# A change to a kernel

A Trainium2 kernel in Tile for eight cores. Each change is traced through the code before it is run; then its result is given, and at the end why.

## The inputs

From the reference program:

~~~python
kernel_name = 'mk_xattn_ffn_d1_seqx_r4_bf0003'
~~~

The reference program's inputs, by name, type and shape, before any split over the cores:

~~~text
x: bfloat16 [32, 112, 256]
ctx_768: bfloat16 [32, 375, 192]
L0_xattn_Wq: bfloat16 [256, 512]
L0_xattn_Wk: bfloat16 [192, 512]
L0_xattn_Wv: bfloat16 [192, 512]
L0_xattn_Wout: bfloat16 [512, 256]
L0_xattn_bout: bfloat16 [256]
L0_ffn_Wr: bfloat16 [256, 8]
L0_ffn_rb: bfloat16 [8]
L0_ffn_W1: bfloat16 [8, 256, 512]
L0_ffn_W2: bfloat16 [8, 512, 256]
L0_ffn_W3: bfloat16 [8, 256, 512]
L0_ffn_Ws1: bfloat16 [256, 512]
L0_ffn_Ws2: bfloat16 [512, 256]
L0_ffn_Ws3: bfloat16 [256, 512]
~~~

## The kernel

This version passes the check below.

~~~python
import concourse.bass as bass
import concourse.tile as tile
from concourse import mybir
from concourse import replica_groups as rg
from concourse import dve_ops
from concourse.masks import make_identity, make_upper_triangular
BF = mybir.dt.bfloat16
F32 = mybir.dt.float32
HF = mybir.dt.float16
ACT = mybir.ActivationFunctionType
ALU = mybir.AluOpType
AX = mybir.AxisListType
NB, T, D, S, C, H, DH = 4, 112, 256, 375, 192, 8, 64
J = 125
TOK = NB * T
E, HID = 8, 512
HT = 2 * T
BIG = 3.0e38
NMIN = 32
ETS = mybir.EngineType
GENG = [ETS.PE, ETS.Activation, ETS.DVE, ETS.Pool]
SHARD = ("core_a", "core_b", "hbm")
def input_shard_spec():
    return {"x": (SHARD, None, None), "ctx_768": (SHARD, None, None)}
def kernel(tc, ins, outs):
    nc = tc.nc
    x_in, ctx_in = ins["x"], ins["ctx_768"]
    out = outs[0]
    with tc.sbuf_pool(name="const", bufs=1) as cp, tc.sbuf_pool(name="work", bufs=3) as wp:
        x = cp.tile([T, NB, D], BF, name="x")
        ctx = cp.tile([J, NB, 3, C], BF, name="ctx")
        wq = cp.tile([128, 2, 512], BF, name="wq")
        wk = cp.tile([96, 2, 512], BF, name="wk")
        wv = cp.tile([96, 2, 512], BF, name="wv")
        wo = cp.tile([128, 4, D], BF, name="wo")
        cr = ctx_in[:, :, :].rearrange("b (p r) c -> p b r c", r=3)
        nc.sync.dma_start(out=ctx[:, 0:1], in_=cr[:, 0:1])
        nc.scalar.dma_start(out=x[:], in_=x_in[:, :, :].rearrange("b t d -> t b d"))
        nc.sync.dma_start(out=wk[:], in_=ins["L0_xattn_Wk"][:, :].rearrange("(k p) n -> p k n", p=96))
        nc.scalar.dma_start(out=wq[:], in_=ins["L0_xattn_Wq"][:, :].rearrange("(k p) n -> p k n", p=128))
        nc.sync.dma_start(out=wv[:], in_=ins["L0_xattn_Wv"][:, :].rearrange("(k p) n -> p k n", p=96))
        nc.sync.dma_start(out=ctx[:, 1:4], in_=cr[:, 1:4])
        bout = cp.tile([T, D], BF, name="bout")
        rb = cp.tile([T, E], BF, name="rb")
        wr = cp.tile([128, 2, E], BF, name="wr")
        nc.sync.dma_start(out=bout[:], in_=ins["L0_xattn_bout"][:].unsqueeze(0).to_broadcast([T, D]))
        nc.sync.dma_start(out=rb[:], in_=ins["L0_ffn_rb"][:].unsqueeze(0).to_broadcast([T, E]))
        nc.sync.dma_start(out=wr[:], in_=ins["L0_ffn_Wr"][:, :].rearrange("(k p) n -> p k n", p=128))
        nc.sync.dma_start(out=wo[:], in_=ins["L0_xattn_Wout"][:, :].rearrange("(k p) n -> p k n", p=128))
        ident = cp.tile([128, 128], BF, name="ident")
        w1 = cp.tile([128, 9, 2, HID], BF, name="w1")
        w3 = cp.tile([128, 9, 2, HID], BF, name="w3")
        w2 = cp.tile([128, 9, 4, D], BF, name="w2")
        nc.sync.dma_start(out=w1[:, 8], in_=ins["L0_ffn_Ws1"][:, :].rearrange("(k p) n -> p k n", p=128))
        nc.sync.dma_start(out=w3[:, 8], in_=ins["L0_ffn_Ws3"][:, :].rearrange("(k p) n -> p k n", p=128))
        nc.sync.dma_start(out=w2[:, 8], in_=ins["L0_ffn_Ws2"][:, :].rearrange("(k p) n -> p k n", p=128))
        for e in range(E):
            nc.sync.dma_start(out=w1[:, e], in_=ins["L0_ffn_W1"][e, :, :].rearrange("(k p) n -> p k n", p=128))
            nc.sync.dma_start(out=w3[:, e], in_=ins["L0_ffn_W3"][e, :, :].rearrange("(k p) n -> p k n", p=128))
            nc.sync.dma_start(out=w2[:, e], in_=ins["L0_ffn_W2"][e, :, :].rearrange("(k p) n -> p k n", p=128))
        idh = cp.tile([128, 128], HF, name="idh")
        mhalf = cp.tile([T, NB], F32, name="mhalf")
        qT = cp.tile([128, 4, TOK], HF, name="qT")
        kT = cp.tile([128, 4, NB, S], HF, name="kT")
        v = cp.tile([J, NB, 3, H, DH + 1], HF, name="v")
        ctxT = cp.tile([96, NB, 2, 3, J], BF, name="ctxT")
        xb = cp.tile([T, NB, D], F32, name="xb")
        oT = cp.tile([128, NB, 4, T], HF, name="oT")
        x1 = cp.tile([T, NB, D], F32, name="x1")
        xnT = cp.tile([128, 2, TOK], HF, name="xnT")
        x2T = cp.tile([128, 2, TOK], HF, name="x2T")
        mv = cp.tile([T, 2, NB, 2], F32, name="mv")
        rz = cp.tile([T, NB, 2, 4], F32, name="rz")
        rs = cp.tile([T, 2, NB], F32, name="rs")
        def ln_stats(src, i, b):
            st = wp.tile([T, 6], F32, name="bnst")
            nc.vector.bn_stats(out=st[:], in_=src)
            nc.vector.bn_aggr(out=mv[:, i, b, :], in_=st[:])
        def ln_rstd(i, lo, hi):
            nc.vector.tensor_scalar(out=rs[:, i, lo:hi], in0=mv[:, i, lo:hi, 1], scalar1=1e-5, scalar2=None, op0=ALU.add)
            nc.gpsimd.tensor_tensor(out=rs[:, i, lo:hi], in0=rs[:, i, lo:hi], in1=mhalf[:, 0:hi - lo], op=ALU.pow)
        def ln_apply(dst, src, i, b):
            nc.vector.tensor_scalar(out=dst, in0=src, scalar1=mv[:, i, b, 0:1], scalar2=rs[:, i, b:b + 1], op0=ALU.subtract, op1=ALU.mult)
        xn = cp.tile([T, NB, D], HF, name="xn")
        x2 = cp.tile([128, NB, D], HF, name="x2")
        yT = [cp.tile([128, 2, 704], BF, name=f"yT{i}") for i in range(2)]
        mine = cp.tile([T, NB, D], BF, name="mine")
        every = cp.tile([T, NB, 8, D], BF, name="every")
        orr = out[:, :, :].rearrange("(r b) t d -> t b r d", r=8)
        zz = cp.tile([128, 512], BF, name="zz")
        lt = cp.tile([T, T], BF, name="lt")
        ones = cp.tile([T, 128], BF, name="ones")
        iota1 = cp.tile([128, 256], BF, name="iota1")
        iota8 = cp.tile([T, E], F32, name="iota8")
        slots = cp.tile([T, 2 * HT], HF, name="slots")
        exs = [cp.tile([J, 3, 2, 4, 128], BF, name=f"ex{i}") for i in range(2)]
        class Half:
            pass
        ybuf = [cp.tile([128, 2, 256], BF, name=f"ye{i}") for i in range(5)]
        hs = []
        for i in range(2):
            q = Half()
            q.i, q.b0, q.t0 = i, 2 * i, i * HT
            q.rkm = cp.tile([128, 2, E], F32, name=f"rkm{i}")
            q.ns, q.offv = {}, {}
            q.sp = [nc.tensor.shape_register(i * E + e) for e in range(E)]
            q.sa = [nc.scalar.shape_register(i * E + e) for e in range(E)]
            q.sv = [nc.vector.shape_register(i * E + e) for e in range(E)]
            q.sw = [nc.vector.shape_register(16 + i * E + e) for e in range(E)]
            hs.append(q)
        A, B = hs
        with tc.psum_pool(name="ps", bufs=4) as pp:
            def consts():
                for t in exs:
                    nc.gpsimd.memset(t[:, :, :, :, T:128], 0.0)
                nc.gpsimd.memset(v[:, :, :, :, DH:DH + 1], 1.0)
                nc.gpsimd.tensor_tensor(out=xb[:], in0=x[:], in1=bout[:].unsqueeze(1).to_broadcast([T, NB, D]), op=ALU.add)
                nc.gpsimd.memset(x2[96:128], 0.0)
                nc.gpsimd.memset(ones[:], 1.0)
                make_upper_triangular(nc, lt[:], val=1.0, diag=False)
                nc.gpsimd.iota(iota1[:], pattern=[[1, 256]], base=1, channel_multiplier=0, allow_small_or_imprecise_dtypes=True)
                nc.gpsimd.iota(iota8[:], pattern=[[1, E]], base=0, channel_multiplier=0, allow_small_or_imprecise_dtypes=True)
                nc.gpsimd.iota(slots[:], pattern=[[1, 2 * HT]], base=0, channel_multiplier=0, allow_small_or_imprecise_dtypes=True)
                for q in hs:
                    nc.gpsimd.memset(q.rkm[:], 0.0)
                for t in ybuf:
                    nc.gpsimd.memset(t[:], 0.0)
            def load_ctx(b, eng="v"):
                pt = pp.tile([96, 2, 3, 128], BF, name="mm")
                for r in range(3):
                    for k in range(2):
                        nc.tensor.transpose(pt[:, k, r, 0:J], ctx[:, b, r, k * 96:(k + 1) * 96], ident[:J, :J])
                (nc.scalar.copy if eng == "a" else nc.vector.tensor_copy)(out=ctxT[:, b], in_=pt[:, :, :, 0:J])
            def kproj(b, m, eng):
                pk = pp.tile([128, S], F32, name="mm")
                for k in range(2):
                    nc.tensor.matmul(pk[:], wk[:, k, m * 128:(m + 1) * 128], ctxT[:, b, k].rearrange("p r j -> p (r j)"), start=k == 0, stop=k == 1)
                if eng == "a":
                    nc.scalar.copy(out=kT[:, m, b, :], in_=pk[:])
                else:
                    nc.vector.tensor_copy(out=kT[:, m, b, :], in_=pk[:])
            def vproj(b, r, eng):
                pv = pp.tile([J, 512], F32, name="mm")
                for k in range(2):
                    nc.tensor.matmul(pv[:], ctxT[:, b, k, r, :], wv[:, k, :], start=k == 0, stop=k == 1)
                src = pv[:].rearrange("p (h d) -> p h d", h=H)
                if eng == "a":
                    nc.scalar.copy(out=v[:, b, r, :, 0:DH], in_=src)
                else:
                    nc.vector.tensor_copy(out=v[:, b, r, :, 0:DH], in_=src)
            def qtrans(h):
                pt = pp.tile([128, 2, HT], HF, name="mm")
                for b in range(2):
                    for k in range(2):
                        nc.tensor.transpose(pt[:, k, b * T:(b + 1) * T], xn[:, 2 * h + b, k * 128:(k + 1) * 128], idh[:T, :T])
                nc.vector.tensor_copy(out=xnT[:, :, h * HT:(h + 1) * HT], in_=pt[:])
            def qproj(h, m, eng):
                hs_ = slice(h * HT, (h + 1) * HT)
                pq = pp.tile([128, HT], F32, name="mm")
                for k in range(2):
                    nc.tensor.matmul(pq[:], wq[:, k, m * 128:(m + 1) * 128], xnT[:, k, hs_], start=k == 0, stop=k == 1)
                (nc.scalar.copy if eng == "a" else nc.vector.tensor_copy)(out=qT[:, m, hs_], in_=pq[:])
            def scores(b, r):
                ex = exs[b % 2]
                if 1:
                    s = pp.tile([J, 2, 512], F32, name="s", bufs=2)
                    for m in range(4):
                        for g in range(2):
                            nc.tensor.matmul(s[:, g, m * T:(m + 1) * T], kT[g * 64:(g + 1) * 64, m, b, r * J:(r + 1) * J],
                                             qT[g * 64:(g + 1) * 64, m, b * T:(b + 1) * T], start=True, stop=True)
                    nc.scalar.activation(out=ex[:, r, :, :, 0:T], in_=s[:, :, 0:4 * T].rearrange("p g (m t) -> p g m t", m=4), func=ACT.Exp, scale=0.125)
            def av(b):
                ex = exs[b % 2]
                pos_[b] = []
                for g in range(2):
                    po = pp.tile([128, 4, 128], F32, name="mm")
                    for m in range(4):
                        for r in range(3):
                            nc.tensor.matmul(po[:, m, 0:DH + 1], ex[:, r, g, m, :], v[:, b, r, 2 * m + g, :], start=r == 0, stop=r == 2)
                    pos_[b].append(po)
            def norm(b):
                o = wp.tile([T, 4, 2, DH], HF, name="o", bufs=2)
                for g, po in enumerate(pos_[b]):
                    nc.vector.reciprocal(out=rz[:, b, g], in_=po[0:T, :, DH])
                for g, po in enumerate(pos_[b]):
                    nc.vector.tensor_tensor(out=o[:, :, g], in0=po[0:T, :, 0:DH], in1=rz[:, b, g].unsqueeze(2).to_broadcast([T, 4, DH]), op=ALU.mult)
                os_[b] = o
            def otrans(b, eng="v"):
                pt = pp.tile([128, 4, T], HF, name="mm")
                for m in range(4):
                    nc.tensor.transpose(pt[:, m, :], os_[b][:, m].rearrange("p g d -> p (g d)"), idh[:T, :T])
                (nc.scalar.copy if eng == "a" else nc.vector.tensor_copy)(out=oT[:, b], in_=pt[:])
            os_, pos_ = {}, {}
            def oproj(b):
                px = pp.tile([T, D], F32, name="mm")
                for m in range(4):
                    nc.tensor.matmul(px[:], oT[:, b, m, :], wo[:, m, :], start=m == 0, stop=m == 3)
                nc.vector.tensor_tensor(out=x1[:, b, :], in0=px[:], in1=xb[:, b, :], op=ALU.add)
            def stats2(b, fill=iter(())):
                st = wp.tile([T, 6], F32, name="bnst")
                nc.vector.bn_stats(out=st[:], in_=x1[:, b, :])
                next(fill, None)
                nc.vector.bn_aggr(out=mv[:, 1, b, :], in_=st[:])
                next(fill, None)
                ln_rstd(1, b, b + 1)
                for _ in fill:
                    pass
            def ln2(b):
                ln_apply(x2[0:T, b, :], x1[:, b, :], 1, b)
            def x2t(b, eng="v"):
                pt = pp.tile([128, 2, T], HF, name="mm")
                for k in range(2):
                    nc.tensor.transpose(pt[:, k, :], x2[0:T, b, k * 128:(k + 1) * 128], idh[:T, :T])
                (nc.scalar.copy if eng == "a" else nc.vector.tensor_copy)(out=x2T[:, :, b * T:(b + 1) * T], in_=pt[:])
            def ptile(shape, dt=F32):
                return pp.tile(shape, dt, name="mm")
            def safe1(q):
                z = rz[:, q.b0:q.b0 + 2].rearrange("p b g m -> p (b g m)")
                q.cok = wp.tile([T, 2, 16], BF, name="cok", bufs=1)
                nc.gpsimd.tensor_scalar(out=q.cok[:, 0], in0=z, scalar1=1e-30, scalar2=None, op0=ALU.is_ge)
                nc.gpsimd.tensor_scalar(out=q.cok[:, 1], in0=z, scalar1=1e20, scalar2=None, op0=ALU.is_le)
            def safe2(q):
                pc = ptile([1, 32])
                nc.tensor.matmul(pc[:], ones[:, 0:1], q.cok[:].rearrange("p k z -> p (k z)"), start=True, stop=True)
                q.cnt = wp.tile([1, 1], mybir.dt.int32, name="cnt")
                with nc.allow_low_precision(reason="a count up to 3584"):
                    nc.vector.tensor_reduce(out=q.cnt[:], in_=pc[:], axis=AX.X, op=ALU.add)
            def guard(q):
                _, vals = nc.values_load_multi_w_load_instructions(q.cnt[:], engines=GENG, min_val=0, max_val=32 * T,
                                                                   skip_runtime_bounds_check_because="a sum of 32 x 112 zeros and ones")
                with tc.If(vals[0] < 32 * T, preferred_fallthrough_block=False):
                    for b in (q.b0, q.b0 + 1):
                        exact(b)
                    if q.i:
                        w = wp.tile([1, 1], F32, name="f")
                        nc.scalar.activation(out=w[:], in_=x1[0:1, 0, 0:1], func=ACT.Silu)
            def exact(b):
                p, pn = (mine[:, 2 * i:2 * i + 2, :].rearrange("p b d -> p (b d)")[:, 0:S] for i in range(2))
                pT = yT[1][0:J, 0, 0:3 * T].rearrange("p (r t) -> p r t", r=3)
                of = yT[1][:, 1, 0:4 * T].rearrange("p (m t) -> p m t", m=4)
                for m in range(4):
                    for g in range(2):
                        gs = slice(g * 64, (g + 1) * 64)
                        ps = ptile([T, S])
                        nc.tensor.matmul(ps[:], qT[gs, m, b * T:(b + 1) * T], kT[gs, m, b, :], start=True, stop=True)
                        f = wp.tile([T, 4], F32, name="f")
                        nc.vector.tensor_reduce(out=f[:, 0:1], in_=ps[:], axis=AX.X, op=ALU.max)
                        nc.vector.tensor_scalar(out=f[:, 1:2], in0=f[:, 0:1], scalar1=-0.125, scalar2=None, op0=ALU.mult)
                        nc.scalar.activation(out=p, in_=ps[:], func=ACT.Exp, bias=f[:, 1:2], scale=0.125, accum_out=f[:, 2:3])
                        nc.vector.reciprocal(out=f[:, 3:4], in_=f[:, 2:3])
                        nc.vector.tensor_scalar(out=pn, in0=p, scalar1=f[:, 3:4], scalar2=None, op0=ALU.mult)
                        pt = ptile([J, 3, T], BF)
                        for r in range(3):
                            nc.tensor.transpose(pt[:, r], pn[:, r * J:(r + 1) * J], ident[:T, :T])
                        nc.scalar.copy(out=pT, in_=pt[:])
                        po = ptile([64, T])
                        for r in range(3):
                            nc.tensor.matmul(po[:], v[:, b, r, 2 * m + g, 0:DH], pT[:, r], start=r == 0, stop=r == 2)
                        nc.scalar.copy(out=of[gs, m], in_=po[:])
                px = ptile([T, D])
                for m in range(4):
                    nc.tensor.matmul(px[:], of[:, m], wo[:, m, :], start=m == 0, stop=m == 3)
                nc.vector.tensor_tensor(out=x1[:, b, :], in0=px[:], in1=xb[:, b, :], op=ALU.add)
                stats2(b)
                ln2(b)
                x2t(b)
            def route1(q):
                q.pl = ptile([T, 2, E])
                for b in range(2):
                    for k in range(2):
                        nc.tensor.matmul(q.pl[:, b, :], x2T[:, k, q.t0 + b * T:q.t0 + (b + 1) * T], wr[:, k, :], start=k == 0, stop=k == 1)
                sel = wp.tile([T, 2, E], F32, name="sel")
                lg = wp.tile([T, 2, E], F32, name="lg", bufs=1)
                yield
                nc.vector.scalar_tensor_tensor(out=sel[:], in0=q.pl[:], scalar=0.0625, in1=rb[:].unsqueeze(1).to_broadcast([T, 2, E]), op0=ALU.mult, op1=ALU.add)
                yield
                nc.scalar.copy(out=lg[:], in_=q.pl[:])
                mx = wp.tile([T, 2, 8], F32, name="mx")
                ix = wp.tile([T, 2, 8], mybir.dt.uint32, name="ix")
                yield
                for b in range(2):
                    nc.vector.max(out=mx[:, b], in_=sel[:, b])
                yield
                for b in range(2):
                    nc.vector.max_index(out=ix[:, b], in_max=mx[:, b], in_values=sel[:, b])
                yield
                idx = wp.tile([T, 2, 2], F32, name="idx")
                nc.vector.tensor_copy(out=idx[:].rearrange("p k b -> p b k"), in_=ix[:, :, 0:2])
                yield
                G = wp.tile([T, 2, 4, E], BF, name="G")
                q.G = G
                i8 = iota8[:].unsqueeze(1).to_broadcast([T, 4, E])
                ib = idx[:].rearrange("p k b -> p (k b)").unsqueeze(2).to_broadcast([T, 4, E])
                nc.vector.tensor_tensor(out=G[:, 0], in0=i8, in1=ib, op=ALU.is_equal)
                nc.vector.tensor_tensor(out=G[:, 1], in0=i8, in1=ib, op=ALU.is_gt)
                yield
                q.M = wp.tile([T, 2, 2, E], BF, name="M")
                nc.vector.tensor_tensor(out=q.M[:], in0=G[:, :, 0:2], in1=G[:, :, 2:4], op=ALU.add)
                df = wp.tile([T, 2, E], F32, name="df")
                t2 = wp.tile([T, 2, E], F32, name="t2")
                dl = q.dl = wp.tile([T, 2], F32, name="dl")
                nc.vector.tensor_tensor(out=df[:], in0=G[:, 0, 0:2], in1=G[:, 0, 2:4], op=ALU.subtract)
                yield
                nc.vector.tensor_tensor(out=t2[:], in0=df[:], in1=lg[:], op=ALU.mult)
                yield
                nc.vector.tensor_reduce(out=dl[:], in_=t2[:], axis=AX.X, op=ALU.add)
            def route2(q):
                M = q.M
                rk = ptile([128, 4, 2 * E])
                q.rk = rk
                cn = rk[:, 2, :].rearrange("p (s e) -> p s e", s=2)
                for b in range(2):
                    nc.tensor.matmul(cn, ones[:], M[:, :, b, :], start=b == 0, stop=b == 1)
                nc.tensor.matmul(rk[0:T, 0, 0:E], lt[:], M[:, 0, 0, :], start=True, stop=True)
                nc.tensor.matmul(rk[0:T, 0, E:2 * E], lt[:], M[:, 0, 1, :], start=True, stop=False)
                nc.tensor.matmul(rk[0:T, 0, E:2 * E], ones[:, 0:T], M[:, 0, 0, :], start=False, stop=True)
                yield
                ci = wp.tile([1, 2, E], mybir.dt.int32, name="ci")
                nc.vector.tensor_scalar(out=ci[:, 0], in0=rk[0:1, 2, 0:E], scalar1=float(NMIN), scalar2=None, op0=ALU.max)
                nc.vector.tensor_copy(out=ci[:, 1], in_=rk[0:1, 2, E:2 * E])
                q.ci = ci
                yield
                nc.vector.scalar_tensor_tensor(out=q.rkm[0:T], in0=rk[0:T, 0, :].rearrange("p (b e) -> p b e", b=2), scalar=1.0, in1=M[:, 0], op0=ALU.add, op1=ALU.mult)
                q.pos = wp.tile([T, 2, E], F32, name="pos")
                offc = wp.tile([T, E], F32, name="offc")
                nc.vector.tensor_copy(out=offc[:], in_=rk[0:T, 2, E:2 * E])
                yield
                nc.vector.tensor_tensor(out=q.pos[:], in0=rk[0:T, 0, :].rearrange("p (b e) -> p b e", b=2), in1=offc[:].unsqueeze(1).to_broadcast([T, 2, E]), op=ALU.add)
            def route3(q):
                th = wp.tile([T, 2], F32, name="th")
                nc.scalar.activation(out=th[:], in_=q.dl[:], func=ACT.Tanh, scale=0.03125)
                q.w = wp.tile([T, 2, 2], F32, name="w")
                for k, sg in ((0, 1.0), (1, -1.0)):
                    nc.gpsimd.tensor_scalar(out=q.w[:, k], in0=th[:], scalar1=sg, scalar2=1.0, op0=ALU.mult, op1=ALU.add)
            def late_regs(q):
                _, v4 = nc.values_load_multi_w_load_instructions(q.ci[:, 1, 4:8], engines=[ETS.DVE], min_val=0, max_val=2 * HT,
                                                                 skip_runtime_bounds_check_because="a prefix sum of counts of 448 slots")
                q.offv = {4 + i: v4[i] for i in range(1, 4)}
            def regs(q, engs):
                why = "a count of tokens, at least NMIN, or a prefix sum of counts of 448 slots"
                for e in engs:
                    if e == ETS.Pool:
                        _, q.off = nc.values_load_multi_w_load_instructions(q.ci[:, 1], engines=[e], min_val=0, max_val=2 * HT, skip_runtime_bounds_check_because=why)
                    else:
                        _, q.ns[e] = nc.values_load_multi_w_load_instructions(q.ci[:, 0], engines=[e], min_val=NMIN, max_val=HT, skip_runtime_bounds_check_because=why)
            def shapes(q, h, engs):
                r = slice(h, h + 4)
                for e in engs:
                    ns = q.ns[e][r]
                    if e == ETS.PE:
                        nc.tensor.move_shape(q.sp[r], [[(1, n)] for n in ns])
                    elif e == ETS.DVE:
                        nc.vector.move_shape(q.sv[r], [[(1, n)] for n in ns])
                        nc.vector.move_shape(q.sw[r], [[(1, n), (256, 2)] for n in ns])
                    else:
                        nc.scalar.move_shape(q.sa[r], [[(1, n), (256, 2)] for n in ns])
            def places(q):
                pk = wp.tile([T, 2, 2, E], F32, name="pk")
                nc.vector.tensor_tensor(out=pk[:], in0=q.G[:, 0].rearrange("p (k b) e -> p k b e", k=2),
                                        in1=q.pos[:].unsqueeze(1).to_broadcast([T, 2, 2, E]), op=ALU.mult)
                pkr = wp.tile([T, 2, 2], F32, name="pkr")
                nc.vector.tensor_reduce(out=pkr[:].rearrange("p k b -> p (k b)"), in_=pk[:].rearrange("p k b e -> p (k b) e"), axis=AX.X, op=ALU.add)
                yield
                oh = wp.tile([T, 2, 2, 2 * HT], HF, name="oh", bufs=2)
                q.PT = wp.tile([T, 4, HT], HF, name="PT", bufs=2)
                for b in range(2):
                    for k in range(2):
                        nc.vector.tensor_scalar(out=oh[:, b, k], in0=slots[:], scalar1=pkr[:, k, b:b + 1], scalar2=q.w[:, k, b:b + 1], op0=ALU.is_equal, op1=ALU.mult)
                        yield
                for h in range(2):
                    pr = ptile([T, 2, HT])
                    for c in range(2):
                        for b in range(2):
                            for k in range(2):
                                nc.tensor.matmul(pr[:, c, b * T:(b + 1) * T], oh[:, b, k, (2 * h + c) * T:(2 * h + c + 1) * T], idh[0:T, 0:T], start=k == 0, stop=k == 1)
                    (nc.vector.tensor_copy if q.i else nc.scalar.copy)(out=q.PT[:, 2 * h:2 * h + 2], in_=pr[:, :, :])
                    yield
            def shared_up(q, pr, defer=False, pool=False):
                if pr == 0:
                    q.hTs = wp.tile([128, 4, 256], BF, name="hTs", bufs=2)
                hT = q.hTs
                if 1:
                    pt = pp.tile([128, 2, 2, 256], F32, name="s", bufs=2)
                    for i, w in ((0, w3), (1, w1)):
                        for j in range(2):
                            m = pr * 2 + j
                            for k in range(2):
                                nc.tensor.matmul(pt[:, i, j, 0:HT], w[:, 8, k, m * 128:(m + 1) * 128], x2T[:, k, q.t0:q.t0 + HT], start=k == 0, stop=k == 1)
                    sl = wp.tile([128, 2, 256], BF, name="sl")
                    nc.scalar.activation(out=sl[:, :, 0:HT], in_=pt[:, 0, :, 0:HT], func=ACT.Silu)
                    if pool:
                        up_ = yT[q.i][:].bitcast(F32)
                        nc.scalar.copy(out=up_[:, :, 0:HT], in_=pt[:, 1, :, 0:HT])
                        nc.gpsimd.tensor_tensor(out=hT[:, pr * 2:pr * 2 + 2, 0:HT], in0=up_[:, :, 0:HT], in1=sl[:, :, 0:HT], op=ALU.mult)
                        return
                    mul = lambda: nc.vector.tensor_tensor(out=hT[:, pr * 2:pr * 2 + 2, 0:HT], in0=pt[:, 1, :, 0:HT], in1=sl[:, :, 0:HT], op=ALU.mult)
                    return mul if defer else mul()
            def shared_down(q, b):
                hT = q.hTs
                if 1:
                    py = ptile([T, D])
                    for m in range(4):
                        nc.tensor.matmul(py[:], hT[:, m, b * T:(b + 1) * T], w2[:, 8, m, :], start=m == 0, stop=m == 3)
                    nc.vector.tensor_tensor(out=x1[:, q.b0 + b, :], in0=py[:], in1=x1[:, q.b0 + b, :], op=ALU.add)
            st = {}
            def pick(q, e):
                sv = q.sv[e]
                P = wp.tile([128, 2, 256], BF, name="P", bufs=4)
                st[q.i, e] = P
                for b in range(2):
                    nc.vector.tensor_scalar(out=P[:, b, 0:HT].shape_from_register(sv), in0=iota1[:, 0:HT].shape_from_register(sv),
                                            scalar1=q.rkm[:, b, e:e + 1], scalar2=None, op0=ALU.is_equal)
            def gather(q, e):
                sp, sa = q.sp[e], q.sa[e]
                P = st[q.i, e]
                g = ptile([128, 2, 256])
                for c in range(2):
                    for b in range(2):
                        nc.tensor.matmul(g[:, c, 0:HT].shape_from_register(sp), x2[:, q.b0 + b, c * 128:(c + 1) * 128], P[:, b, 0:HT].shape_from_register(sp),
                                         start=b == 0, stop=b == 1)
                xg = wp.tile([128, 2, 256], BF, name="xg", bufs=5)
                nc.scalar.activation(out=xg[:, :, 0:HT].shape_from_register(sa), in_=g[:, :, 0:HT].shape_from_register(sa), func=ACT.Copy)
                st[q.i, e] = [xg, None]
            def up(q, e, pr):
                sp, sa, sw = q.sp[e], q.sa[e], q.sw[e]
                xg = st[q.i, e][0]
                if pr == 0:
                    st[q.i, e][1] = wp.tile([128, 4, 256], BF, name="hT", bufs=4)
                hT = st[q.i, e][1]
                pt = pp.tile([128, 2, 2, 256], F32, name="s", bufs=2)
                for i, w in ((0, w3), (1, w1)):
                    for j in range(2):
                        m = pr * 2 + j
                        for k in range(2):
                            nc.tensor.matmul(pt[:, i, j, 0:HT].shape_from_register(sp), w[:, e, k, m * 128:(m + 1) * 128],
                                             xg[:, k, 0:HT].shape_from_register(sp), start=k == 0, stop=k == 1)
                sl = wp.tile([128, 2, 256], BF, name="sl")
                nc.scalar.activation(out=sl[:, :, 0:HT].shape_from_register(sa), in_=pt[:, 0, :, 0:HT].shape_from_register(sa), func=ACT.Silu)
                nc.vector.custom_op(dve_ops.TENSOR_MUL_SAT, out=hT[:, pr * 2:pr * 2 + 2, 0:HT].shape_from_register(sw), in0=pt[:, 1, :, 0:HT].shape_from_register(sw),
                                    in1=sl[:, :, 0:HT].shape_from_register(sw), s0=BIG, s1=-BIG)
            def down(q, e):
                sp, sv = q.sp[e], q.sv[e]
                xg, hT = st.pop((q.i, e))
                y = ptile([128, 2, 256])
                for c in range(2):
                    for m in range(4):
                        nc.tensor.matmul(y[:, c, 0:HT].shape_from_register(sp), w2[:, e, m, c * 128:(c + 1) * 128], hT[:, m, 0:HT].shape_from_register(sp),
                                         start=m == 0, stop=m == 3)
                ye = ybuf[(q.i * E + e) % len(ybuf)]
                if q.i and e < 5:
                    nc.vector.tensor_copy(out=ye[:, :, 0:HT].shape_from_register(q.sw[e]), in_=y[:, :, 0:HT].shape_from_register(q.sw[e]))
                else:
                    nc.scalar.activation(out=ye[:, :, 0:HT].shape_from_register(q.sa[e]), in_=y[:, :, 0:HT].shape_from_register(q.sa[e]), func=ACT.Copy)
                if e in q.offv:
                    nc.vector.tensor_copy(out=yT[q.i][:, :, bass.ds(q.offv[e], HT)], in_=ye[:, :, 0:HT])
                else:
                    nc.gpsimd.tensor_copy(out=yT[q.i][:, :, bass.ds(q.off[e], HT)], in_=ye[:, :, 0:HT])
            def combine(q, cc):
                ys = wp.tile([T, 4, D], BF, name="ys", bufs=1)
                for h in range(2):
                    pt = None if q.i else ptile([T, 2, D], BF)
                    for c in range(2 * h, 2 * h + 2):
                        if q.i:
                            pt = pp.tile([T, 1, D], BF, name="s", bufs=2) if h else ptile([T, 1, D], BF)
                        for k in range(2):
                            nc.tensor.transpose(pt[:, 0 if q.i else c % 2, k * 128:(k + 1) * 128], yT[q.i][:, k, c * T:(c + 1) * T], ident[:])
                        if q.i:
                            (nc.vector.tensor_copy if c % 2 else nc.scalar.copy)(out=ys[:, c], in_=pt[:, 0])
                    if not q.i:
                        (nc.vector.tensor_copy if h else nc.scalar.copy)(out=ys[:, 2 * h:2 * h + 2], in_=pt[:])
                    yield
                for b in range(2):
                    py = ptile([T, D])
                    for c in range(4):
                        nc.tensor.matmul(py[:], q.PT[:, c, b * T:(b + 1) * T], ys[:, c, :], start=c == 0, stop=c == 3)
                    bb = q.b0 + b
                    nc.vector.scalar_tensor_tensor(out=mine[:, bb], in0=py[:], scalar=0.5, in1=x1[:, bb, :], op0=ALU.mult, op1=ALU.add)
                    yield
            def send(cc, bs, queues):
                n = 4
                for arm in tc.SwitchCoreId([ETS.Pool] + list(dict.fromkeys(e for e, _ in queues))):
                    rank = arm.logical % 8
                    pas = [rg.PhysicalAddress.from_phys(rg.logical_to_physical_core_id(arm.logical - rank + r, arm.node_id_4), node_id=arm.node_id_4) for r in range(8)]
                    masks = [rg.get_dma_mask_from_physical(p.phys, pas[0].phys) for p in pas]
                    for b in bs:
                        cc.remote_dma(every[:, b, rank], mine[:, b], remote_sem=cc.sems[2 * b + rank // n], pid=pas[0].pnc, routing_id=pas[0].rid, dma_engine_mask=masks[rank])
                    if rank == 0:
                        for g, (_, queue) in enumerate(queues):
                            for b in bs:
                                rs_ = slice(n * g, n * g + n)
                                cc.wait_inc(cc.sems[2 * b + g], sum(bin(m).count("1") for m in masks[rs_]), acquire=[every[:, b, rs_]])
                                queue.dma_start(out=orr[:, b, rs_], in_=every[:, b, rs_])
            def warm(n, cols=512, tag="mm"):
                pd = pp.tile([128, 512] if tag == "mm" else [128, 1024], F32, name=tag, bufs=4 if tag == "mm" else 2)
                for _ in range(n):
                    nc.tensor.matmul(pd[:, 0:cols], zz[:, 0:128], zz[:, 0:cols], start=True, stop=True)
            def attention():
                make_identity(nc, ident[:])
                nc.gpsimd.memset(mhalf[:], -0.5)
                nc.vector.memset(zz[:], 0.0)
                nc.vector.tensor_copy(out=idh[:], in_=ident[:])
                warm(5)
                load_ctx(0)
                warm(2)
                for b in range(2):
                    ln_stats(x[:, b, :], 0, b)
                ln_rstd(0, 0, 2)
                for m in range(4):
                    kproj(0, m, "a")
                ln_stats(x[:, 2, :], 0, 2)
                for b in range(2):
                    ln_apply(xn[:, b, :], x[:, b, :], 0, b)
                vproj(0, 0, "a")
                qtrans(0)
                ln_stats(x[:, 3, :], 0, 3)
                ln_rstd(0, 2, NB)
                consts()
                vproj(0, 1, "a")
                for m in range(4):
                    qproj(0, m, "a" if m % 2 else "v")
                load_ctx(1)
                scores(0, 0)
                scores(0, 1)
                vproj(0, 2, "v")
                for b in range(2, NB):
                    ln_apply(xn[:, b, :], x[:, b, :], 0, b)
                ra = route1(A)
                def ra1(k):
                    for _ in range(k):
                        next(ra, None)
                for b in range(3):
                    kproj(b + 1, 0, "v")
                    if b == 2:
                        safe2(A)
                    if b:
                        ln2(b - 1)
                    kproj(b + 1, 1, "a")
                    if b == 0:
                        scores(0, 2)
                    kproj(b + 1, 2, "v")
                    if b == 2:
                        av(b)
                        norm(b)
                        x2t(b - 1, "a")
                        kproj(b + 1, 3, "a")
                        guard(A)
                        ra1(2)
                        otrans(b)
                        ra1(1)
                    else:
                        kproj(b + 1, 3, "a")
                    if b == 1:
                        av(b)
                        norm(b)
                        x2t(b - 1, "a")
                    if b < 2:
                        load_ctx(b + 2)
                    if b == 0:
                        qtrans(1)
                        av(0)
                        norm(0)
                    scores(b + 1, 0)
                    scores(b + 1, 1)
                    if b == 0:
                        qproj(1, 0, "v")
                    if b == 1:
                        otrans(b)
                    vproj(b + 1, 0, "v" if b else "a")
                    if b == 2:
                        ra1(3)
                    if b == 0:
                        otrans(b)
                    if b == 1:
                        safe1(A)
                    if b == 0:
                        qproj(1, 1, "v")
                    vproj(b + 1, 1, "a")
                    if b == 2:
                        ra1(2)
                    oproj(b)
                    if b == 0:
                        qproj(1, 2, "v")
                    if b == 2:
                        vproj(b + 1, 2, "a")
                        scores(b + 1, 2)
                        rank = route2(A)
                        next(rank)
                        stats2(b, rank)
                        regs(A, [ETS.DVE, ETS.Pool])
                        shapes(A, 0, [ETS.DVE])
                        A.rest = ra
                    else:
                        stats2(b)
                        vproj(b + 1, 2, "a")
                        scores(b + 1, 2)
                    if b == 0:
                        qproj(1, 3, "v")
            def ffn(cc):
                rb_ = route1(B)
                def rb1(k):
                    for _ in range(k):
                        next(rb_, None)
                tw = wp.tile([1, 1], F32, name="f")
                nc.scalar.activation(out=tw[:], in_=x1[0:1, 0, 0:1], func=ACT.Silu)
                regs(A, [ETS.Activation])
                shapes(A, 0, [ETS.Activation])
                mul0 = shared_up(A, 0, True)
                av(3)
                norm(3)
                shared_up(A, 1, pool=True)
                regs(A, [ETS.PE])
                shapes(A, 0, [ETS.PE])
                pick(A, 0)
                ln2(2)
                otrans(3)
                gather(A, 0)
                x2t(2, "a")
                safe1(B)
                pick(A, 1)
                mul0()
                oproj(3)
                gather(A, 1)
                stats2(3, A.rest)
                pick(A, 2)
                shapes(A, 4, [ETS.DVE, ETS.Activation, ETS.PE])
                items = [(A, 0), (A, 1), (A, 2), (B, -1)] + [(A, e) for e in range(3, E)] + [(B, e) for e in range(E)]
                n = len(items)
                pa, pb, ca, cb = places(A), places(B), combine(A, cc), combine(B, cc)
                def go_up(i, pr):
                    if i < n:
                        q, e = items[i]
                        shared_up(q, pr, pool=pr == 1) if e < 0 else up(q, e, pr)
                def go_pick(i):
                    if i < n and items[i][1] >= 0:
                        pick(*items[i])
                def go_gather(i):
                    if i < n and items[i][1] >= 0:
                        gather(*items[i])
                def go_down(i):
                    if i >= 0:
                        q, e = items[i]
                        if e < 0:
                            shared_down(q, 0)
                        else:
                            down(q, e)
                def nx(g, k=1):
                    return lambda: [next(g, None) for _ in range(k)]
                AL = [ETS.DVE, ETS.Activation, ETS.PE]
                mid = {2: [nx(rb_, 2)]}
                pre = {0: [lambda: shared_down(A, 0), lambda: ln2(3), lambda: safe2(B)], 1: [lambda: x2t(3, "v"), lambda: route3(A)], 2: [nx(rb_, 5)], 3: [nx(rb_, 9)],
                       4: [lambda: [None for _ in route2(B)]], 5: [nx(pa)], 6: [nx(pa)], 7: [nx(pa)], 8: [nx(pa), lambda: shapes(B, 4, AL)], 9: [nx(pa), nx(pb)],
                       10: [nx(pa), nx(pb)], 11: [nx(pa), nx(pb)], 12: [nx(pb)], 13: [nx(pb)], 15: [nx(pb)], 16: [nx(pb)]}
                post = {0: [lambda: shared_down(A, 1)], 1: [lambda: guard(B)],
                        4: [lambda: regs(B, AL + [ETS.Pool]), lambda: route3(B)], 5: [lambda: shapes(B, 0, AL)], 6: [lambda: shared_down(B, 1)],
                        11: [nx(ca)], 12: [nx(ca)], 13: [nx(ca)], 14: [nx(ca, 2), lambda: send(cc, (0, 1), [(ETS.SP, nc.sync)] * 2), lambda: late_regs(B)]}
                def run(table, i):
                    for f in table.get(i, ()):
                        f()
                for i in range(n + 2):
                    go_up(i, 0)
                    go_pick(i + 3)
                    run(mid, i)
                    go_up(i, 1)
                    if i:
                        go_gather(i + 2)
                    run(pre, i)
                    if not i:
                        go_gather(i + 2)
                    go_down(i - 2)
                    run(post, i)
                warm(2)
                for _ in cb:
                    pass
            with tc.collective(replica_groups=[list(range(8))], shared_outs=[every[:]], sems=2 * NB) as cc:
                with tc.manual_schedule(engines={ETS.PE, ETS.Activation, ETS.DVE, ETS.Pool}):
                    attention()
                    ffn(cc)
                send(cc, (2, 3), [(ETS.SP, nc.sync), (ETS.Activation, nc.scalar)])
~~~

## The check

Each version is built for the chip and then run in the instruction-level simulator with its race detector on. The run must end, and the outputs must be finite and agree with the reference within bounds. A version can fail by a data race, a semaphore race, a deadlock, NaN or inf, wrong values, a read of memory that it has not written, or a refusal by the build. The simulator fills memory that was never written with NaN and refuses most reads of bytes that still belong to an earlier tile. Tile gives a tile its slot at its first write; tiles of one tag take their slots in the order in which the code first writes them, while other ready work may be reordered; a deadlock over slots is found when the kernel is built.

## Change 1, to the kernel above

~~~diff
--- before.py
+++ after.py
@@ -30,16 +30,25 @@
         x = cp.tile([T, NB, D], BF, name="x")
         ctx = cp.tile([J, NB, 3, C], BF, name="ctx")
         wq = cp.tile([128, 2, 512], BF, name="wq")
-        wk = cp.tile([96, 2, 512], BF, name="wk")
-        wv = cp.tile([96, 2, 512], BF, name="wv")
+        wk = cp.tile([128, 512], BF, name="wk")
+        wk2 = cp.tile([128, 512], BF, name="wk2")
+        wv = cp.tile([128, 512], BF, name="wv")
+        wv2 = cp.tile([128, 512], BF, name="wv2")
         wo = cp.tile([128, 4, D], BF, name="wo")
         cr = ctx_in[:, :, :].rearrange("b (p r) c -> p b r c", r=3)
         nc.sync.dma_start(out=ctx[:, 0:1], in_=cr[:, 0:1])
-        nc.scalar.dma_start(out=x[:], in_=x_in[:, :, :].rearrange("b t d -> t b d"))
-        nc.sync.dma_start(out=wk[:], in_=ins["L0_xattn_Wk"][:, :].rearrange("(k p) n -> p k n", p=96))
+        xr = x_in[:, :, :].rearrange("b t d -> t b d")
+        def twice(queue, dst, w):
+            queue.dma_start(out=dst[:].rearrange("(g p) n -> g p n", g=2), in_=w[128:C, :].unsqueeze(0).to_broadcast([2, 64, 512]))
+        nc.scalar.dma_start(out=x[:, 0:2], in_=xr[:, 0:2])
+        nc.sync.dma_start(out=wk[:], in_=ins["L0_xattn_Wk"][0:128, :])
+        twice(nc.scalar, wk2, ins["L0_xattn_Wk"])
+        nc.sync.dma_start(out=wv[:], in_=ins["L0_xattn_Wv"][0:128, :])
+        twice(nc.sync, wv2, ins["L0_xattn_Wv"])
         nc.scalar.dma_start(out=wq[:], in_=ins["L0_xattn_Wq"][:, :].rearrange("(k p) n -> p k n", p=128))
-        nc.sync.dma_start(out=wv[:], in_=ins["L0_xattn_Wv"][:, :].rearrange("(k p) n -> p k n", p=96))
-        nc.sync.dma_start(out=ctx[:, 1:4], in_=cr[:, 1:4])
+        nc.sync.dma_start(out=ctx[:, 1:2], in_=cr[:, 1:2])
+        nc.scalar.dma_start(out=x[:, 2:4], in_=xr[:, 2:4])
+        nc.sync.dma_start(out=ctx[:, 2:4], in_=cr[:, 2:4])
         bout = cp.tile([T, D], BF, name="bout")
         rb = cp.tile([T, E], BF, name="rb")
         wr = cp.tile([128, 2, E], BF, name="wr")
@@ -63,7 +72,7 @@
         qT = cp.tile([128, 4, TOK], HF, name="qT")
         kT = cp.tile([128, 4, NB, S], HF, name="kT")
         v = cp.tile([J, NB, 3, H, DH + 1], HF, name="v")
-        ctxT = cp.tile([96, NB, 2, 3, J], BF, name="ctxT")
+        ctxT = cp.tile([128, NB, 2, 3, J], BF, name="ctxT")
         xb = cp.tile([T, NB, D], F32, name="xb")
         oT = cp.tile([128, NB, 4, T], HF, name="oT")
         x1 = cp.tile([T, NB, D], F32, name="x1")
@@ -125,29 +134,62 @@
                     nc.gpsimd.memset(q.rkm[:], 0.0)
                 for t in ybuf:
                     nc.gpsimd.memset(t[:], 0.0)
+                for b in range(2, NB):
+                    dup_ctx(b, nc.gpsimd)
             def load_ctx(b, eng="v"):
-                pt = pp.tile([96, 2, 3, 128], BF, name="mm")
+                pt = pp.tile([128, 2, 3, 128], BF, name="mm")
                 for r in range(3):
-                    for k in range(2):
-                        nc.tensor.transpose(pt[:, k, r, 0:J], ctx[:, b, r, k * 96:(k + 1) * 96], ident[:J, :J])
-                (nc.scalar.copy if eng == "a" else nc.vector.tensor_copy)(out=ctxT[:, b], in_=pt[:, :, :, 0:J])
-            def kproj(b, m, eng):
-                pk = pp.tile([128, S], F32, name="mm")
-                for k in range(2):
-                    nc.tensor.matmul(pk[:], wk[:, k, m * 128:(m + 1) * 128], ctxT[:, b, k].rearrange("p r j -> p (r j)"), start=k == 0, stop=k == 1)
-                if eng == "a":
-                    nc.scalar.copy(out=kT[:, m, b, :], in_=pk[:])
+                    nc.tensor.transpose(pt[:, 0, r, 0:J], ctx[:, b, r, 0:128], ident[:J, :J])
+                for r in range(3):
+                    nc.tensor.transpose(pt[:, 1, r, 0:J], ctxd(b)[:, r], ident[:J, :J])
+                evac(eng, ctxT[:, b], pt[:, :, :, 0:J])
+            def evac(eng, out, in_):
+                (nc.scalar.copy if eng == "a" else nc.vector.tensor_copy)(out=out, in_=in_)
+            def ctxd(b):
+                return yT[b % 2][0:J, 0, 0:384].rearrange("p (r c) -> p r c", r=3)
+            def dup_ctx(b, eng):
+                eng.tensor_copy(out=ctxd(b).rearrange("p r (g c) -> p r g c", g=2), in_=ctx[:, b, :, 128:C].unsqueeze(2).to_broadcast([J, 3, 2, 64]))
+            def kbanks(b):
+                banks[b, 0] = [pp.tile([128, S], F32, name="mm") for _ in range(4)]
+            def vbanks(b, tag="mm"):
+                if tag == "mm":
+                    banks[b, 1] = [pp.tile([J, 512], F32, name="mm") for _ in range(4)]
                 else:
-                    nc.vector.tensor_copy(out=kT[:, m, b, :], in_=pk[:])
-            def vproj(b, r, eng):
-                pv = pp.tile([J, 512], F32, name="mm")
-                for k in range(2):
-                    nc.tensor.matmul(pv[:], ctxT[:, b, k, r, :], wv[:, k, :], start=k == 0, stop=k == 1)
-                src = pv[:].rearrange("p (h d) -> p h d", h=H)
-                if eng == "a":
-                    nc.scalar.copy(out=v[:, b, r, :, 0:DH], in_=src)
-                else:
-                    nc.vector.tensor_copy(out=v[:, b, r, :, 0:DH], in_=src)
+                    banks[b, 1] = [t[:, g] for t in [pp.tile([J, 2, 512], F32, name="s", bufs=2) for _ in range(2)] for g in range(2)]
+            def k128(b, m, eng=None):
+                first = eng is None
+                nc.tensor.matmul(banks[b, 0][m][:, 0:S], wk[:, m * 128:(m + 1) * 128], ctxT[:, b, 0].rearrange("p r j -> p (r j)"), start=first, stop=not first)
+                if eng:
+                    evac(eng, kT[:, m, b, :], banks[b, 0][m][:, 0:S])
+            def k64(b, engs=None):
+                first = engs is None
+                for i in range(2):
+                    for g in range(2):
+                        m, gs = 2 * i + g, slice(g * 64, (g + 1) * 64)
+                        nc.tensor.matmul(banks[b, 0][m][:, 0:S], wk2[gs, m * 128:(m + 1) * 128], ctxT[gs, b, 1].rearrange("p r j -> p (r j)"), start=first, stop=not first)
+                    for m in (2 * i, 2 * i + 1):
+                        if engs:
+                            evac(engs[m], kT[:, m, b, :], banks[b, 0][m][:, 0:S])
+            def vpart(i):
+                return (i, 0, 512) if i < 2 else (2, (i - 2) * 256, 256)
+            def vevac(b, i, eng):
+                r, c0, n = vpart(i)
+                evac(eng, v[:, b, r, c0 // DH:(c0 + n) // DH, 0:DH], banks[b, 1][i][:, 0:n].rearrange("p (h d) -> p h d", d=DH))
+            def v128(b, i, eng=None):
+                r, c0, n = vpart(i)
+                first = eng is None
+                nc.tensor.matmul(banks[b, 1][i][:, 0:n], ctxT[:, b, 0, r, :], wv[:, c0:c0 + n], start=first, stop=not first)
+                if eng:
+                    vevac(b, i, eng)
+            def v64(b, engs=None):
+                first = engs is None
+                for i in range(4):
+                    r, c0, n = vpart(i)
+                    gs = slice((i % 2) * 64, (i % 2) * 64 + 64)
+                    nc.tensor.matmul(banks[b, 1][i][:, 0:n], ctxT[gs, b, 1, r, :], wv2[gs, c0:c0 + n], start=first, stop=not first)
+                if engs:
+                    for i in range(4):
+                        vevac(b, i, engs[i])
             def qtrans(h):
                 pt = pp.tile([128, 2, HT], HF, name="mm")
                 for b in range(2):
@@ -190,7 +232,7 @@
                 for m in range(4):
                     nc.tensor.transpose(pt[:, m, :], os_[b][:, m].rearrange("p g d -> p (g d)"), idh[:T, :T])
                 (nc.scalar.copy if eng == "a" else nc.vector.tensor_copy)(out=oT[:, b], in_=pt[:])
-            os_, pos_ = {}, {}
+            os_, pos_, banks = {}, {}, {}
             def oproj(b):
                 px = pp.tile([T, D], F32, name="mm")
                 for m in range(4):
@@ -500,89 +542,86 @@
                 nc.vector.memset(zz[:], 0.0)
                 nc.vector.tensor_copy(out=idh[:], in_=ident[:])
                 warm(5)
+                dup_ctx(0, nc.vector)
                 load_ctx(0)
                 warm(2)
                 for b in range(2):
                     ln_stats(x[:, b, :], 0, b)
                 ln_rstd(0, 0, 2)
+                dup_ctx(1, nc.gpsimd)
+                kbanks(0)
+                vbanks(0, "s")
                 for m in range(4):
-                    kproj(0, m, "a")
-                ln_stats(x[:, 2, :], 0, 2)
+                    k128(0, m)
+                for i in range(4):
+                    v128(0, i)
+                k64(0, "aaaa")
+                v64(0, "avvv")
                 for b in range(2):
                     ln_apply(xn[:, b, :], x[:, b, :], 0, b)
-                vproj(0, 0, "a")
                 qtrans(0)
-                ln_stats(x[:, 3, :], 0, 3)
+                for b in range(2, NB):
+                    ln_stats(x[:, b, :], 0, b)
                 ln_rstd(0, 2, NB)
                 consts()
-                vproj(0, 1, "a")
+                load_ctx(1)
                 for m in range(4):
                     qproj(0, m, "a" if m % 2 else "v")
-                load_ctx(1)
                 scores(0, 0)
                 scores(0, 1)
-                vproj(0, 2, "v")
                 for b in range(2, NB):
                     ln_apply(xn[:, b, :], x[:, b, :], 0, b)
                 ra = route1(A)
                 def ra1(k):
                     for _ in range(k):
                         next(ra, None)
+                scores(0, 2)
+                kbanks(1)
+                k64(1)
                 for b in range(3):
-                    kproj(b + 1, 0, "v")
+                    n = b + 1
+                    for m in range(4):
+                        k128(n, m, "va"[m % 2])
+                        if m == 0 and b:
+                            ln2(b - 1)
                     if b == 2:
                         safe2(A)
+                    av(b)
+                    norm(b)
                     if b:
-                        ln2(b - 1)
-                    kproj(b + 1, 1, "a")
-                    if b == 0:
-                        scores(0, 2)
-                    kproj(b + 1, 2, "v")
+                        x2t(b - 1, "a")
                     if b == 2:
-                        av(b)
-                        norm(b)
-                        x2t(b - 1, "a")
-                        kproj(b + 1, 3, "a")
                         guard(A)
                         ra1(2)
                         otrans(b)
                         ra1(1)
-                    else:
-                        kproj(b + 1, 3, "a")
-                    if b == 1:
-                        av(b)
-                        norm(b)
-                        x2t(b - 1, "a")
                     if b < 2:
                         load_ctx(b + 2)
                     if b == 0:
                         qtrans(1)
-                        av(0)
-                        norm(0)
-                    scores(b + 1, 0)
-                    scores(b + 1, 1)
-                    if b == 0:
-                        qproj(1, 0, "v")
-                    if b == 1:
-                        otrans(b)
-                    vproj(b + 1, 0, "v" if b else "a")
+                    scores(n, 0)
+                    scores(n, 1)
+                    vbanks(n)
+                    v64(n)
+                    v128(n, 0, "v")
+                    v128(n, 1, "a")
+                    v128(n, 2, "v")
+                    v128(n, 3, "a")
                     if b == 2:
-                        ra1(3)
-                    if b == 0:
+                        ra1(5)
+                    else:
                         otrans(b)
                     if b == 1:
                         safe1(A)
                     if b == 0:
+                        qproj(1, 0, "v")
                         qproj(1, 1, "v")
-                    vproj(b + 1, 1, "a")
-                    if b == 2:
-                        ra1(2)
                     oproj(b)
                     if b == 0:
                         qproj(1, 2, "v")
+                        qproj(1, 3, "v")
                     if b == 2:
-                        vproj(b + 1, 2, "a")
-                        scores(b + 1, 2)
+                        scores(n, 2)
                         rank = route2(A)
                         next(rank)
                         stats2(b, rank)
@@ -591,10 +630,9 @@
                         A.rest = ra
                     else:
                         stats2(b)
-                        vproj(b + 1, 2, "a")
-                        scores(b + 1, 2)
-                    if b == 0:
-                        qproj(1, 3, "v")
+                        scores(n, 2)
+                        kbanks(n + 1)
+                        k64(n + 1)
             def ffn(cc):
                 rb_ = route1(B)
                 def rb1(k):
~~~

### Trace

1. Hunks in order.
 - Weights: `wk`, `wv` become [128,512], with new `wk2`, `wv2` filled by `twice`. The x and ctx loads are split.
 - `ctxT` grows from 96 to 128 partitions.
 - `consts()` gains `dup_ctx(b, nc.gpsimd)` for b = 2, 3.
 - `load_ctx` now transposes channels 0:128 of `ctx`, then the staged copy `ctxd(b)`, which lies in `yT[b % 2]`.
 - `kproj`/`vproj` become `k128`, `k64`, `v128`, `v64` over `banks`, which hold four "mm" slots or both "s" tiles.
 - `banks` is added as a dict.
 - `attention()` is reordered around these.

2. Space. Old `wk` is 2 x 512 x 2 = 2048 bytes per partition. New `wk` plus `wk2` is 1024 + 1024 bytes. `wv` is the same. `ctxT` keeps its bytes per partition, and staging reuses `yT`. There is no growth.

3. The `twice` DMA. Its source is `w[128:C, :]`, 64 rows, broadcast to [2, 64, 512]. Its destination is `dst[:].rearrange("(g p) n -> g p n", g=2)`. Does the second dimension step partitions? Yes: g steps 64 rows and p steps one. The Trainium skill's DMA page warns that a non-leading SBUF dimension stepping whole partitions is mis-addressed. Here, however, 64 steps of p make exactly one step of g, so the two dimensions fold into one leading dimension of 128 partitions. Whether the builder folds them is not in the printed lines. This stays an open risk.

4. Channel split. `ctxT[:, b, 0]` holds channels 0:128 against `wk[0:128]`. `ctxT[:, b, 1]` holds channels 128:192 twice, at partitions 0:64 and 64:128, and `wk2` holds the matching rows twice. `k64` with g=0 contracts partitions 0:64 and g=1 contracts 64:128. Each m gets one 64-row product, so K over 192 channels is complete. `vpart` gives (0,0,512), (1,0,512), (2,0,256), (2,256,256), so all three r and all eight heads are covered: 256 // 64 = 4 gives heads 4:8. The arithmetic is right if the staged copy holds the right batch.

5. Accumulation flags and banks. For b=0, `k128(0, m)` starts and `k64(0, "aaaa")` finishes. For later b, `k64(n)` starts and `k128` finishes. Each group owns its bank, `[128, S]` F32 being 1500 bytes padded to one bank. In `vbanks(0, "s")`, `t[:, g]` of [J,2,512] F32 is one bank each, giving four banks. No second `start` falls into an open group. Do two row tiles meet in one bank? m=0 uses rows 0:64 and m=1 rows 64:128, in different banks. `v64` alternates in the same way. The full-array matmul on the same bank shares rows with its 64-row partner, so these are not disjoint row tiles. This closes.

6. Slot order on "mm" (four slots). `kbanks(1); k64(1)` first writes all four. The next "mm" writes are `av(0)`'s, after `k128(1, 0..3, ...)` has evacuated each bank. `ln2(b - 1)` between them takes no PSUM, and `safe2` comes after all four evacuations. In the b=2 trip, `q.pl` is held by `route1`. `ra1(2)` issues the matmul and `sel`, and after `otrans` `ra1(1)` issues `nc.scalar.copy(out=lg[:], in_=q.pl[:])`, its last read. All this precedes `vbanks(3)`; `v64(3)` then takes four slots freed by earlier readers. At the end of b=0 and b=1, `kbanks(n + 1)` follows `oproj` and `stats2`, with no "mm" tile left unread. On "s", both tiles of `vbanks(0, "s")` are read by `v64(0, "avvv")` before `scores(0, 0)`. No slot cycle is seen.

7. Operand legality of `dup_ctx`. `ctx[:, b, :, 128:C].unsqueeze(2)` broadcasts to [J,3,2,64], and the destination is an SBUF view of 384 elements inside a 704-wide row. VectorE and GpSimd both work on SBUF here, and PSUM is not touched. `pt` in `load_ctx` is 768 BF elements, 1536 bytes, within one bank. Transposes of 125 columns start at multiples of 128, so the half-word after an odd count is padding that `pt[:, :, :, 0:J]` never reads. Legal.

8. Who writes `ctxd(b)` before each `load_ctx(b)`? The buffer index is `yT[b % 2]`, so batches 0 and 2 share `yT[0]` and batches 1 and 3 share `yT[1]`, at the same bytes `[0:J, 0, 0:384]`. The sequence in `attention()` is:
 - `dup_ctx(0, nc.vector)` writes `yT[0]` from batch 0.
 - `load_ctx(0)` reads `yT[0]`: batch 0, right.
 - `dup_ctx(1, nc.gpsimd)` writes `yT[1]` from batch 1.
 - `consts()` runs `for b in range(2, NB): dup_ctx(b, nc.gpsimd)`, so batch 2 goes to `yT[0]` and batch 3 to `yT[1]`.
 - `load_ctx(1)` comes directly after `consts()` and reads `ctxd(1)`, which is `yT[1]`.

 Does anything read `yT[1]` between the two writes? `kbanks`, `k128`, `v128`, `k64`, `v64`, `ln_apply`, `qtrans`, `ln_stats` and `ln_rstd` touch no `yT`. So batch 1's copy is overwritten before its only reader.

9. Could scheduling rescue this? Dependencies follow the order in which the code writes the accesses: `load_ctx(1)` is a read after the write of `dup_ctx(3)`, so it waits for that write. The result is an ordered read of batch 3's channels, with no race. The bytes were written and belong to the same tile, so there is no NaN or stale-tile refusal either. The error is deterministic.

10. Remaining loads. `load_ctx(2)` in trip b=0 reads `yT[0]` with batch 2, right. `load_ctx(3)` in trip b=1 reads `yT[1]` with batch 3, right. Later users of `yT` (`exact`, `up_`, `down`, `combine`) come after both. Only batch 1 of each core is damaged.

11. Size of the damage. `ctxT[:, 1, 1]` carries the wrong 64 of 192 channels, so every key and value of batch 1 has a third of its contraction taken from another sequence. This changes the softmax weights, the attention output, `x1`, the layer norm and the top-2 routing of 112 tokens per core, where a changed choice of expert moves the output by a whole expert's contribution. The values stay finite, and `guard` only catches bad reciprocal sums. The check's bounds are not printed, so a small share of doubt remains.

12. Weighing. The overwrite of `yT[1]` by `dup_ctx(3)` before `load_ctx(1)` is certain on every schedule. The `twice` destination pattern is only possible trouble, and would show earlier, as a refusal or unwritten memory. Slots, banks and flags hold. The forecast is finite but wrong values in the second batch of every core.

Verdict before the run: it gives wrong values (chance of passing: 7 in 100).

### Result

The version read memory that it had not written, or went out of bounds.

~~~text
concourse.bass_interp.WorkerFailure: Worker process crashed during simulation: 1 (exit code 1), 2 (exit code 1), 3 (exit code 1), 4 (exit code 1), 5 (exit code 1), 6 (exit code 1), 7 (exit code 1), 8 (exit code 1)
Worker 1 raised ValueError: wk2_104: access pattern [[32768, 2], [1, 32768]] at element offset 0, with 2-byte elements, spans bytes [0, 65536) of each partition, counted from the tensor's first byte there, but the tensor's bytes there are [0, 1024). On trn2 a run past the end does not wrap into the next partition: it lands on whatever is allocated after the tensor in the same one. Keep the access inside the tensor, or allocate one tensor that covers the whole range
(The other workers' errors are in this exception's `raised`, and on stderr.)
~~~

## Trying a fix

Step 3's risk is the fault: for `wk2`, g's step of 64 rows of 512 is the message's 32768, read inside one partition of 1024 bytes. `wv2` shares `twice`, so each half needs its own DMA. Step 8's overwrite of `yT[1]` also stands: `load_ctx(1)` must precede `consts()`.

~~~diff
--- before.py
+++ after.py
@@ -40,5 +40,6 @@
         xr = x_in[:, :, :].rearrange("b t d -> t b d")
         def twice(queue, dst, w):
-            queue.dma_start(out=dst[:].rearrange("(g p) n -> g p n", g=2), in_=w[128:C, :].unsqueeze(0).to_broadcast([2, 64, 512]))
+            for g in range(2):
+                queue.dma_start(out=dst[g * 64:(g + 1) * 64, :], in_=w[128:C, :])
         nc.scalar.dma_start(out=x[:, 0:2], in_=xr[:, 0:2])
         nc.sync.dma_start(out=wk[:], in_=ins["L0_xattn_Wk"][0:128, :])
@@ -564,6 +565,6 @@
                     ln_stats(x[:, b, :], 0, b)
                 ln_rstd(0, 2, NB)
+                load_ctx(1)
                 consts()
-                load_ctx(1)
                 for m in range(4):
                     qproj(0, m, "a" if m % 2 else "v")
~~~

Each DMA now fills 64 partitions with 512 elements, inside the tensor, and the pair covers all 128. `load_ctx(1)` reads batch 1 from `yT[1]`, and `dup_ctx(3)` then waits for those transposes; they need nothing later on Pool, so no cycle arises. Space and the order of first writes on "mm" stay. What remains is a fault hidden by the early crash, most likely in the mix of 64-row and 128-row matmuls over one bank. Chance of passing: 86 in 100.

The patched version passed the check.

One reading given before the run needs correcting. In the message, g is dim 0, `[32768, 2]`, and it picks partitions 0 and 64. The run inside one partition is `[1, 32768]`: the 64 rows of p joined with the 512 elements of n, which makes 65536 bytes against a row of 1024.

The run confirms the two edits together: `twice` cures the refusal for both `wk2` and `wv2`, and the values are within bounds. No run tested the swap alone, so the need for it rests on the code. The patch cures rather than quiets. It gives up the single broadcast DMA for each tensor. The same order also results from moving only the `dup_ctx` loop behind `load_ctx(1)`. The patched version was not run on a chip.

## Why change 1 failed

Only dim 0 of an SBUF access pattern picks partitions; later dims step inside the row (a DMA destination walked through a DGE shape register is exempt). Here g is dim 0, so p, which should also step partitions, runs on inside the row. The rule is in the Trainium skill's DMA page, and in its SBUF page for compute operands. Before the change, the weight loads used `(k p) n -> p k n` on the DRAM side, which left the partitions as the tile's dim 0.

The second fault follows from the code: a read gets the last write traced before it, so a reused buffer must be read before it is refilled. `load_ctx` had taken its data straight from `ctx`, with no staging.

A chip would be harmed by the first: the DMA page says that such a pattern builds, runs and puts data into unrelated SBUF bytes (measured on trn2). This kernel on a chip: not run.

The trace in hindsight. Step 3 quoted the right line and the right warning, then argued "64 steps of p make exactly one step of g, so the two dimensions fold into one leading dimension of 128 partitions" and left the folding to the builder. That was an assumption.

Step 12 then ranked it as "only possible trouble", although it noted that it would show earlier.

Steps 8 to 10 hold on the printed code. The first run stopped before their fault could show, and the patched version does not have it.

To carry over. When a DMA's SBUF side is rearranged as `(g p) n -> g p n`, take the partitions from dim 0 alone and compare the bytes of all later dims with the tensor's row. Do not count on the dims folding back together.
